# A change to a kernel

A Trainium2 kernel in raw Bass. Each change is traced through the code before it is run; then its result is given, and at the end why.

## The inputs

From the reference program:

~~~python
kernel_name = 'mk_perceiver_d2_seqx_r4_350da2'
~~~

The reference program's inputs, by name, type and shape:

~~~text
x: float32 [16, 64, 256]
ctx_1024: float32 [16, 1601, 256]
L0_xattn_wq: float32 [256, 256]
L0_xattn_bq: float32 [256]
L0_xattn_wk: float32 [256, 256]
L0_xattn_bk: float32 [256]
L0_xattn_wv: float32 [256, 256]
L0_xattn_bv: float32 [256]
L0_xattn_wo: float32 [256, 256]
L0_xattn_bo: float32 [256]
L0_attn_context: float32 [2, 512, 192]
L0_attn_Wq: float32 [256, 1024]
L0_attn_Wk: float32 [192, 1024]
L0_attn_Wv: float32 [192, 1024]
L0_attn_Wout: float32 [1024, 256]
L0_attn_bout: float32 [256]
L0_ffn_gate_w1: float32 [256, 256]
L0_ffn_gate_b1: float32 [256]
L0_ffn_gate_w2: float32 [8, 256]
L0_ffn_gate_b2: float32 [8]
L0_ffn_W1: float32 [1024, 256]
L0_ffn_b1: float32 [1024]
L0_ffn_W2: float32 [256, 1024]
L0_ffn_b2: float32 [256]
L0_ffn_TW1: float32 [8, 1024, 256]
L0_ffn_Tb1: float32 [8, 1024]
L0_ffn_TW2: float32 [8, 256, 1024]
L0_ffn_Tb2: float32 [8, 256]
L1_xattn_Wq: float32 [256, 256]
L1_xattn_bq: float32 [256]
L1_xattn_Wk: float32 [16, 256]
L1_xattn_bk: float32 [16]
L1_xattn_Wv: float32 [16, 256]
L1_xattn_bv: float32 [16]
L1_xattn_Wo: float32 [256, 256]
L1_xattn_bo: float32 [256]
L1_attn_Wq: float32 [256, 256]
L1_attn_bq: float32 [256]
L1_attn_Wk: float32 [256, 256]
L1_attn_bk: float32 [256]
L1_attn_Wv: float32 [256, 256]
L1_attn_bv: float32 [256]
L1_attn_Wo: float32 [256, 256]
L1_attn_bo: float32 [256]
L1_attn_slopes: float32 [16]
L1_ffn_ln1_w: float32 [256]
L1_ffn_ln2_w: float32 [256]
L1_ffn_Wq: float32 [256, 256]
L1_ffn_Wk: float32 [256, 64]
L1_ffn_Wv: float32 [256, 64]
L1_ffn_Wo: float32 [256, 256]
L1_ffn_Wr: float32 [256, 8]
L1_ffn_Wg: float32 [8, 256, 512]
L1_ffn_Wu: float32 [8, 256, 512]
L1_ffn_Wd: float32 [8, 512, 256]
~~~

## The kernel

This version passes the check below. Parts that the changes do not touch are left out, as marked.

~~~python
from contextlib import ExitStack, contextmanager
import numpy as np
import concourse.bass as bass
from concourse import mybir
F32 = mybir.dt.float32
I32 = mybir.dt.int32
ALU = mybir.AluOpType
ACT = mybir.ActivationFunctionType
AX = mybir.AxisListType.X
P = 128
BATCH, SEQ, DIM = 16, 64, 256
TOKENS = BATCH * SEQ
TILES = TOKENS // P
CHUNKS = DIM // P
BANK = 512
HALVES = TOKENS // BANK
HEADS, HEAD_DIM = 16, 16
PAIRS = HEADS // 2
GROUP_PAIRS = 4
GROUPS = 2
GROUP_HEADS = 8
KEYS = 1601
KEY_TILES = -(-KEYS // P)
KEYS_PADDED = KEY_TILES * P
LAST_KEYS = KEYS - (KEY_TILES - 1) * P
# ... lines 26 to 50 left out
def norm_block(core, name, src, dst, dst_t, centered, feature_scale=None, loads=(), fills=(), again=None, bulk=None, moments_ready=False,
# ... lines 52 to 55 left out
    with ExitStack() as stack:
        stats, moments = core.stats, core.moments
        units = 2
        spread = [core.sbuf(stack, f"{name}_spread{i}", [P, 3, TILES]) for i in range(rounds)]
# ... lines 60 to 66 left out
        spread_ready = core.sem(stack, f"{name}_spread_ready")
# ... lines 68 to 80 left out
        with core.block() as block:
# ... lines 82 to 106 left out
            def _(dve):
# ... lines 108 to 130 left out
                dve.sem_inc(spread_ready, 1)
                inverse_root(0)
                if again is not None:
# ... lines 134 to 136 left out
                    dve.sem_inc(spread_ready, 1)
# ... lines 138 to 180 left out
            def _(act):
                for i in range(rounds):
                    act.wait_ge(spread_ready, i + 1)
                    nc.scalar.activation(spread[i][:, 1], spread[i][:, 0], ACT.Sqrt).then_inc(root_ready, 1)
# ... lines 185 to 198 left out
def dense_block(core, name, tasks, copies=(), pool_program=None):
# ... lines 200 to 267 left out
def add_projection(core, name, heads_t, chunks, weights, x, limit=None):
# ... lines 269 to 294 left out
        def sb(stack, name, shape, dtype=F32):
            return core.sbuf(stack, f"{layer}_{name}", shape, dtype)
# ... lines 297 to 303 left out
def cross_attention_block(core, layer, x, wo, wk, wv, bk, bv, bo, w_shared, b_shared, scratch, heads_t):
# ... lines 305 to 316 left out
    with ExitStack() as stack:
        def sb(name, shape, dtype=F32):
            return core.sbuf(stack, f"{layer}_{name}", shape, dtype)
# ... lines 320 to 324 left out
        both = []
# ... lines 326 to 391 left out
        def project(pe, b, parity, u, bank, moved):
# ... lines 393 to 402 left out
            if what == "values":
                for i, t in enumerate(v_units[n]):
                    rows = P if t < KEY_TILES - 1 else LAST_KEYS
# ... lines 406 to 454 left out
        def first_block(first):
            wq, bq = core.sbuf(first, f"{layer}_wq", [P, CHUNKS, DIM]), core.sbuf(first, f"{layer}_bq", [P, GROUPS])
            xn, xn_t = core.sbuf(first, f"{layer}_xn", [P, TILES, DIM]), core.sbuf(first, f"{layer}_xn_t", [P, CHUNKS, TOKENS])
            parts = [core.sbuf(first, f"{layer}_q_part{i}", [P, GROUPS, TOKENS], F32R) for i in range(2)]
            stats, moments = core.stats, core.moments
            spread, rstd = core.sbuf(first, f"{layer}_spread", [P, 3, TILES]), core.sbuf(first, f"{layer}_rstd", [P, TILES])
# ... lines 461 to 465 left out
            x_loaded = [core.sem(first, f"{layer}_x_loaded{i}") for i in range(HALVES)]
# ... lines 467 to 476 left out
            spread_ready = core.sem(first, f"{layer}_spread_ready")
# ... lines 478 to 485 left out
            with core.block() as block:
# ... lines 487 to 556 left out
                def _(dve):
# ... lines 558 to 572 left out
                    dve.sem_inc(spread_ready, 1)
# ... lines 574 to 598 left out
                def _(act):
                    act.wait_ge(spread_ready, 1)
                    nc.scalar.activation(spread[:, 1], spread[:, 0], ACT.Sqrt).then_inc(root_ready, 1)
# ... lines 602 to 652 left out
        with core.block() as block:
# ... lines 654 to 695 left out
            def _(pe):
# ... lines 697 to 716 left out
                def weigh(b, parity, g):
                    group = GROUPS * b + g
                    if g == 0:
                        pe.wait_ge(projection_moved, U * (b + 1))
                    pe.wait_ge(turned_moved, 2 * GROUP_PAIRS * (group + 1))
                    if not (isinstance(b, int) and group == 0):
                        pe.wait_ge(heads_ready, group)
                    for t in range(KEY_TILES):
                        rows = P if t < KEY_TILES - 1 else LAST_KEYS
# ... lines 726 to 731 left out
                    pe.wait_ge(row_scale_ready, group + 1)
# ... lines 733 to 767 left out
            def _(dve):
# ... lines 769 to 779 left out
                def invert_sums(b, g):
                    group = GROUPS * b + g
                    dve.wait_ge(exps_done, 2 * GROUP_PAIRS * (group + 1))
                    nc.vector.tensor_tensor(totals[:, 0], sums[g][:, :, 0], sums[g][:, :, 1], ALU.add).then_inc(sums_added, 1)
                    dve.wait_ge(sums_added, group + 1)
                    nc.vector.reciprocal(totals[:, 1], totals[:, 0]).then_inc(sums_inverted, 1)
                    dve.wait_ge(sums_inverted, group + 1)
# ... lines 787 to 789 left out
                def keep_heads(b, g):
                    group = GROUPS * b + g
                    dve.wait_ge(weighed_ready, group + 1)
                    nc.vector.tensor_scalar(mixed[:, 0], weighed[:, 0, 0:SEQ], core.even_head[:], None, ALU.mult).then_inc(mixed_ready, 1)
                    dve.wait_ge(mixed_ready, 3 * group + 1)
                    nc.vector.scalar_tensor_tensor(mixed[:, 1], weighed[:, 0, SEQ:P], core.odd_head[:], mixed[:, 0],
                                                   ALU.mult, ALU.add).then_inc(mixed_ready, 1)
                    dve.wait_ge(mixed_ready, 3 * group + 2)
                    nc.vector.tensor_tensor(mixed[:, 0], mixed[:, 1], weighed[:, 0, P:P + SEQ], ALU.mult).then_inc(mixed_ready, 1)
                    dve.wait_ge(mixed_ready, 3 * group + 3)
# ... lines 800 to 868 left out
QUERY_TILES = 4
def wide_attention(core):
    nc, dram, x = core.nc, core.dram, core.x
    with ExitStack() as outer:
# ... lines 873 to 875 left out
        with ExitStack() as inner:
            xn_t = core.sbuf(inner, "wide_xn_t", [P, CHUNKS, TOKENS])
# ... lines 878 to 881 left out
            with ExitStack() as norm:
                xn = core.sbuf(norm, "wide_xn", [P, TILES, DIM])
                norm_block(core, "wide_norm", x, xn, xn_t, True, moments_ready=True, loads=[(ctx[:], dram["L0_attn_ctx_t"])] + [
                    (tile[h][:], dram[f"L0_attn_{n}"][h]) for h in range(2) for tile, n in ((w_q, "wq"), (w_k, "wk"), (w_v, "wv"))])
            wide_attention_block(core, xn_t, ctx, w_q, w_k, w_v, wout, bout, heads_t)
        add_projection(core, "wide_out", heads_t, WIDE_HEADS, wout, x)
def wide_attention_block(core, xn_t, ctx, w_q, w_k, w_v, wout, bout, heads_t):
# ... lines 889 to 892 left out
    WIDE_GROUPS = TILES // QUERY_TILES
    with ExitStack() as stack:
        def sb(name, shape):
            return core.sbuf(stack, f"wide_{name}", shape)
# ... lines 897 to 925 left out
        with core.block() as block:
# ... lines 927 to 938 left out
            def _(pool):
                pool.wait_ge(out_loaded, 32)
                nc.gpsimd.tensor_tensor(x[:], x[:], bout[:].unsqueeze(1).to_broadcast([P, TILES, DIM]), ALU.add)
            @block.tensor
            def _(pe):
                def project(h, parity, u):
# ... lines 945 to 948 left out
                    for k in range(CHUNKS):
                        if u < 2:
                            last = nc.tensor.matmul(projected[:, 0, :], w_q[parity][:, k, :],
                                                    xn_t[:, k, u * BANK:(u + 1) * BANK], start=k == 0, stop=k == 1)
# ... lines 953 to 962 left out
                def score(h, parity, t):
# ... lines 964 to 966 left out
                    for s in range(HALVES):
# ... lines 968 to 979 left out
                def weigh(h, parity, g):
                    group = WIDE_GROUPS * h + g
                    if g == 0:
                        pe.wait_ge(projection_moved, U * h + U)
                    pe.wait_ge(turned_moved, QUERY_TILES * (group + 1))
                    if not (isinstance(h, int) and group == 0):
                        pe.wait_ge(heads_ready, group)
# ... lines 987 to 1056 left out
            def _(act):
                def move_turned(h, t):
                    n = TILES * h + t
                    act.wait_ge(turned_ready, n + 1)
                    group = WIDE_GROUPS * h + t // QUERY_TILES
                    if t % QUERY_TILES == 0 and not (isinstance(h, int) and group < 2):
                        act.wait_ge(weighed_ready, group - 1)
# ... lines 1064 to 1073 left out
                                             bias=stats[t % 2][:, 1:2], scale=SCALE,
                                             accum_out=stats[t % 2][:, 2:3]).then_inc(exp_done, 1)
                        if t > 0:
                            move_turned(h, t - 1)
                        elif not first:
                            move_turned(h - 1, TILES - 1)
                over_heads(head)
                move_turned(WIDE_HEADS - 1, TILES - 1)
TASKS = 8
HIDDEN = 1024
# ... lines 1084 to 1089 stand in the diff
    with ExitStack() as outer:
        def sb(stack, name, shape):
            return core.sbuf(stack, f"ffn_{name}", shape)
# ... lines 1093 to 1099 stand in the diff
            norm_block(core, "ffn_norm", x, xn, xn_t, True, loads=[(gw1[:], dram["gate_w1"]), (gb1[:], dram["gate_b1"])] + [
                (t[:], dram[n]) for t, n in ((gate_tiles["gw2"], "gate_w2"), (gate_tiles["gw2_wide"], "gate_w2_wide"),
                                             (gate_tiles["gb2_wide"], "gate_b2_wide"), (gate_tiles["spread_mask"], "spread_mask"),
                                             (gate_tiles["task_b1"], "ffn_task_b1"), (gate_tiles["task_b2"], "ffn_task_b2"))]
                + [(gate_tiles["gb2_column"][:], dram["gate_b2"].unsqueeze(1))],
                tasks=feature_tasks(core, [(gw1, CHUNKS, xn_t, gate_t, gb1, True)]), task_loads=2, moments_ready=True)
        merged_ffn_block(core, xn_t, gate_t, gate_tiles)
def merged_ffn_block(core, xn_t, gate_t, gate_tiles):
    nc, dram, x = core.nc, core.dram, core.x
    with ExitStack() as stack:
        def sb(name, shape):
            return core.sbuf(stack, f"ffn_{name}", shape)
        def sem(name):
            return core.sem(stack, f"ffn_{name}")
        gw2, gw2_wide, gb2_column, gb2_wide, spread_mask, task_b1, task_b2 = (
            gate_tiles[n] for n in ("gw2", "gw2_wide", "gb2_column", "gb2_wide", "spread_mask", "task_b1", "task_b2"))
        base_1, base_2 = sb("base_1", [P, CHUNKS, HIDDEN]), sb("base_2", [P, HIDDEN_TILES, DIM])
        task_1 = [sb(f"task_1_{i}", [P, CHUNKS, P // SPREAD, P]) for i in range(2)]
        task_2 = [sb(f"task_2_{i}", [P, DIM // SPREAD, P]) for i in range(2)]
        mean = sb("mean", [P, CHUNKS, BATCH])
# ... lines 1120 to 1126 stand in the diff
        hidden_t = sb("hidden_t", [P, HIDDEN_TILES, TOKENS])
        merging = core.banks(stack, "ffn_merging", 2)
        up_psum = core.banks(stack, "ffn_up_psum", HALVES)
        down_psum = core.banks(stack, "ffn_down_psum", TILES // 2)
        bases_loaded = sem("bases_loaded")
        task_1_loaded = [sem(f"task_1_loaded{i}") for i in range(2)]
        task_2_loaded = [sem(f"task_2_loaded{i}") for i in range(2)]
        mean_steps = sem("mean_steps")
        gates_done = sem("gates_done")
        gate_rows_ready = sem("gate_rows_ready")
        spread_ready = sem("spread_ready")
        bias_1_done = sem("bias_1_done")
        bias_1_ready = sem("bias_1_ready")
        merge_done = sem("merge_done")
        merge_moved = sem("merge_moved")
        up_done = sem("up_done")
        hidden_ready = sem("hidden_ready")
        down_step_done = sem("down_step_done")
# ... lines 1145 to 1150 stand in the diff
            return MERGE_UNITS * (2 * k + 2 if k < HIDDEN_TILES - 1 else 2 * k + 1)
        with core.block() as block:
            @block.sync
            def _(sp):
                def load_1(m):
                    sp.dma_start(task_1[m % 2][:], dram["ffn_task_1"][m]).then_inc(task_1_loaded[m % 2], 16)
                def load_2(k):
                    sp.dma_start(task_2[k % 2][:], dram["ffn_task_2"][k]).then_inc(task_2_loaded[k % 2], 16)
                load_1(0)
                sp.dma_start(base_1[:], dram["ffn_base_1"]).then_inc(bases_loaded, 16)
                load_1(1)
                load_2(0)
                sp.dma_start(base_2[:], dram["ffn_base_2"]).then_inc(bases_loaded, 16)
                load_2(1)
                for m in range(HIDDEN_TILES - 2):
                    sp.wait_ge(merge_done, first_units(m) + MERGE_UNITS)
                    load_1(m + 2)
                    sp.wait_ge(merge_done, second_units(m) + MERGE_UNITS)
                    load_2(m + 2)
            @block.tensor
            def _(pe):
                def merge_unit(n, blocks):
# ... lines 1173 to 1213 stand in the diff
                    nc.tensor.matmul(merging[:, 0, 0:BATCH], gw2_wide[:, k, :], mean[:, k, :], start=k == 0, stop=k == CHUNKS - 1)
                for k in range(CHUNKS):
                    last = nc.tensor.matmul(merging[0:TASKS, 1, 0:BATCH], gw2[:, k, :], mean[:, k, :],
                                            start=k == 0, stop=k == CHUNKS - 1)
                last.then_inc(gates_done, 1)
                pe.wait_ge(gate_rows_ready, 1)
                for m in range(HIDDEN_TILES):
                    last = nc.tensor.matmul(up_psum[:, 0, m * BATCH:(m + 1) * BATCH], task_b1[:, m * P:(m + 1) * P], gates[:],
# ... lines 1222 to 1243 stand in the diff
                    for j in range(MERGE_UNITS):
                        c, q = divmod(j, MERGE_UNITS // 2)
                        n = first_units(m) + j
# ... lines 1247 to 1256 stand in the diff
                    for j in range(MERGE_UNITS):
                        n = second_units(k) + j
# ... lines 1259 to 1268 stand in the diff
                dve.wait_ge(mean_steps, 1)
                nc.vector.tensor_scalar(mean[:], mean[:], 1.0 / SEQ, None, ALU.mult).then_inc(mean_steps, 1)
                dve.wait_ge(gates_done, 1)
# ... lines 1272 to 1279 stand in the diff
                dve.wait_ge(bases_loaded, 32)
                dve.wait_ge(bias_1_done, 1)
                nc.vector.tensor_copy(bias_1[:].rearrange("p m b -> p (m b)"),
                                      up_psum[:, 0, 0:HIDDEN_TILES * BATCH]).then_inc(bias_1_ready, 1)
                move_first(0)
                for m in range(HIDDEN_TILES):
                    if m < HIDDEN_TILES - 1:
                        move_first(m + 1)
                    move_second(m)
                for i in range(TILES // 2):
                    dve.wait_ge(down_ready, i + 1)
                    nc.vector.tensor_tensor(x[:, 2 * i:2 * i + 2, :], down_psum[:, i, :].rearrange("p (t n) -> p t n", t=2),
# ... lines 1292 to 1299 left out
            def _(act):
                act.wait_ge(bias_1_ready, 1)
                for m in range(HIDDEN_TILES):
                    for half in range(HALVES):
                        act.wait_ge(up_done, HALVES * m + half + 1)
                        for i in range(BATCH // HALVES):
                            b = half * (BATCH // HALVES) + i
                            last = nc.scalar.activation(hidden_t[:, m, b * SEQ:(b + 1) * SEQ],
                                                        up_psum[:, half, i * SEQ:(i + 1) * SEQ], ACT.Gelu_apprx_tanh,
                                                        bias=bias_1[:, m, b:b + 1])
                        last.then_inc(hidden_ready, 1)
# ... lines 1311 to 1317 left out
        def sb(stack, name, shape, dtype=F32):
            return core.sbuf(stack, f"shared_{name}", shape, dtype)
# ... lines 1320 to 1333 left out
def shared_attention_block(core, k, q, wq, bq, v, v1, bv, bo, scratch, heads_t):
# ... lines 1335 to 1337 left out
    COLUMN_TILES = 4
# ... lines 1339 to 1345 left out
    with ExitStack() as stack:
        def sb(name, shape, dtype=F32):
            return core.sbuf(stack, f"shared_{name}", shape, dtype)
# ... lines 1349 to 1356 left out
        rows = sb("rows", [P, 2, COLUMN_TILES, HEAD_DIM])
# ... lines 1358 to 1362 left out
        query_units = [(m, half) for half in range(HALVES) for m in range(CHUNKS)]
# ... lines 1364 to 1397 left out
        with core.block() as block:
# ... lines 1399 to 1446 left out
            def _(pool):
# ... lines 1448 to 1453 left out
                nc.gpsimd.tensor_tensor(core.x[:], core.x[:], bo[:].unsqueeze(1).to_broadcast([P, TILES, DIM]), ALU.add)
            @block.tensor
            def _(pe):
                def fill_ring(b, i):
                    n, half = divmod(i, 2)
# ... lines 1459 to 1494 left out
                def weigh(b, t):
# ... lines 1496 to 1503 left out
                    for c in range(COLUMN_TILES):
                        last = nc.tensor.matmul(weighed[b % 2][32 * c:32 * (c + 1), 0, 0:TILE_COLS], v[0:m, b, t, :],
                                                exps[n % 2][0:m, c * TILE_COLS:(c + 1) * TILE_COLS],
                                                start=t == 0, stop=t == KEY_TILES - 1, skip_group_check=True)
# ... lines 1508 to 1514 left out
                def second_turn(b):
                    pe.wait_ge(rows_ready, b + 1)
                    nc.tensor.transpose(weighed[b % 2][:, 0, TILE_COLS:TILE_COLS + P],
                                        rows[:].rearrange("p i c d -> p (i c d)"), core.ident[:]).then_inc(second_turned, 1)
# ... lines 1519 to 1551 left out
            def _(dve):
                def take_maximum(b, i):
                    n, half = divmod(i, 2)
# ... lines 1555 to 1570 left out
                def divide(b):
# ... lines 1572 to 1577 left out
                    nc.vector.tensor_tensor(rows[:], turned[:, :, :, 0:HEAD_DIM],
                                            inverse[:].unsqueeze(3).to_broadcast([P, 2, COLUMN_TILES, HEAD_DIM]), ALU.mult).then_inc(rows_ready, 1)
# ... lines 1580 to 1658 left out
def self_attention_block(core, name, q_t, v, bias, bv, heads_t, fills=(), out_bias=None):
# ... lines 1660 to 1665 left out
    with ExitStack() as stack:
        def sb(n, shape):
            return core.sbuf(stack, f"{name}_{n}", shape)
# ... lines 1669 to 1694 left out
        with core.block() as block:
# ... lines 1696 to 1706 left out
            def _(pe):
                def score(u):
                    if u >= 2:
                        pe.wait_ge(logits_ready, u - 1)
                    for g in range(GROUPS):
                        for i in range(2):
                            b = 2 * u + i
                            last = nc.tensor.matmul(scores[u % 2][i * SEQ:(i + 1) * SEQ, g, :].rearrange("p (j k) -> p j k", k=SEQ),
                                                    q_t[:, g, b * SEQ:(b + 1) * SEQ],
                                                    core.k_blocks[:, g, :, b * SEQ:(b + 1) * SEQ], start=True, stop=True,
                                                    skip_group_check=True)
# ... lines 1718 to 1760 left out
            def _(dve):
# ... lines 1762 to 1774 left out
                def divide(u):
# ... lines 1776 to 1780 left out
                    nc.vector.tensor_tensor(mixed[:].rearrange("p n e d -> p e n d"), ratios[:, :, :, 0:HEAD_DIM],
                                            inverse[:].unsqueeze(3).to_broadcast([P, 2, PAIRS, HEAD_DIM]), ALU.mult).then_inc(mixed_ready, 1)
# ... lines 1783 to 1825 left out
def alibi_attention(core):
    nc, dram, x = core.nc, core.dram, core.x
    with ExitStack() as stack:
        def sb(name, shape):
            return core.sbuf(stack, f"alibi_{name}", shape)
# ... lines 1831 to 1835 left out
        xn, xn_t = sb("xn", [P, TILES, DIM]), sb("xn_t", [P, CHUNKS, TOKENS])
# ... lines 1837 to 1852 left out
EXPERT_TILES = EXPERT_HIDDEN // P
# ... lines 1854 to 1877 left out
        def sb(stack, name, shape):
            return core.sbuf(stack, f"moe_{name}", shape)
# ... lines 1880 to 1909 left out
def choice_block(core, w_in, w_out, weights_loaded, by_slot, sources, targets, tile_expert):
# ... lines 1911 to 1916 left out
    with ExitStack() as stack:
        def sb(name, s):
            return core.sbuf(stack, f"router_{name}", s)
# ... lines 1920 to 1922 left out
        spread, rstd = sb("spread", [P, 3, TILES]), sb("rstd", [P, TILES])
# ... lines 1924 to 1957 left out
        spread_ready = sem("spread_ready")
# ... lines 1959 to 1969 left out
        with core.block() as block:
# ... lines 1971 to 2018 left out
            def _(act):
# ... lines 2020 to 2025 left out
                act.wait_ge(spread_ready, 1)
                nc.scalar.activation(spread[:, 1], spread[:, 0], ACT.Sqrt).then_inc(root_ready, 1)
# ... lines 2028 to 2033 left out
                act.dma_start(core.rows.rearrange("(p t) n -> p t n", p=P), hn[:]).then_inc(rows_stored, 16)
                act.wait_ge(rows_stored, 16)
            @block.vector
            def _(dve):
# ... lines 2038 to 2062 left out
                nc.vector.tensor_tensor(spread[:, 0], spread[:, 0], spread[:, 1], ALU.add).then_inc(spread_ready, 1)
# ... lines 2064 to 2068 left out
                nc.vector.reciprocal(rstd[:], spread[:, 2]).then_inc(rstd_ready, 1)
# ... lines 2070 to 2118 left out
                for c in range(0, PICKS, R_UNITS):
                    if c % TILES == 0:
# ... lines 2121 to 2124 left out
                        step(nc.vector.tensor_tensor(filling[:, part, 1, :], inside[:, part, :],
                                                     ratios[:, c // TILES, :].unsqueeze(2).to_broadcast(fill), ALU.mult))
                    some = [P, R_UNITS, P]
                    nc.vector.tensor_tensor(row_of[:, c:c + R_UNITS, :], number[:, c:c + R_UNITS].unsqueeze(2).to_broadcast(some),
                                            row_number.unsqueeze(1).to_broadcast(some), ALU.is_equal).then_inc(row_of_ready, 1)
                step(nc.vector.tensor_tensor(tiles[:], tiles[:], best[:, 0:EXPERTS], ALU.add))
                wide_tiles = [P, SLOT_TILES, EXPERTS]
                step(nc.vector.tensor_tensor(passed[:], tile_number[:, 0:SLOT_TILES].unsqueeze(2).to_broadcast(wide_tiles),
                                             tiles[:].unsqueeze(1).to_broadcast(wide_tiles), ALU.is_ge))
# ... lines 2134 to 2141 left out
def experts_block(core, w_in, w_out, weights_loaded, shares, sources, targets, tile_expert, out):
    nc, x, h = core.nc, core.x, core.h
    IN_BUFFERS, OUT_BUFFERS = 4, 3
    LAST_UNITS = TILES // 2
    with ExitStack() as stack:
        def sb(name, shape):
            return core.sbuf(stack, f"experts_{name}", shape)
        def sem(name):
            return core.sem(stack, f"experts_{name}")
        rows = [sb(f"rows{i}", [P, DIM]) for i in range(IN_BUFFERS)]
        rows_t = [sb(f"rows_t{i}", [P, CHUNKS, P]) for i in range(2)]
        gate = [sb(f"gate{i}", [P, EXPERT_HIDDEN]) for i in range(2)]
        hidden_t = [sb(f"hidden_t{i}", [P, EXPERT_TILES, P]) for i in range(2)]
# ... lines 2155 to 2167 left out
        hidden_ready = sem("hidden_ready")
# ... lines 2169 to 2176 left out
        with core.block() as block:
            @block.gpsimd
            def _(pool):
                def gather(i):
                    if i >= IN_BUFFERS:
                        pool.wait_ge(rows_turned_ready, i - IN_BUFFERS + 1)
                    nc.gpsimd.indirect_dma_start(rows[i % IN_BUFFERS][:], None, core.rows,
# ... lines 2184 to 2213 left out
            def _(pe):
                def turn_rows(i):
# ... lines 2216 to 2218 left out
                    for c in range(CHUNKS):
                        last = nc.tensor.transpose(rows_turned[:, 0, c * P:(c + 1) * P], rows[i % IN_BUFFERS][:, c * P:(c + 1) * P],
                                                   core.ident[:])
                    last.then_inc(rows_turned_ready, 1)
                def up(i, w, psum, ready):
                    for m in range(EXPERT_TILES):
                        for k in range(CHUNKS):
                            last = nc.tensor.matmul(psum[:, 0, m * P:(m + 1) * P], tile_w_in[i % 2][:, w, k, m * P:(m + 1) * P],
                                                    rows_t[i % 2][:, k, :], start=k == 0, stop=k == CHUNKS - 1)
                    last.then_inc(ready, 1)
                def down(i):
                    pe.wait_ge(w_out_placed, i + 1)
                    pe.wait_ge(hidden_ready, i + 1)
                    if i >= 2:
                        pe.wait_ge(outs_moved, i - 1)
                    for m in range(EXPERT_TILES):
                        last = nc.tensor.matmul(downs[i % 2][:, 0, 0:DIM], hidden_t[i % 2][:, m, :], tile_w_out[i % 2][:, m, :],
                                                start=m == 0, stop=m == EXPERT_TILES - 1)
                    last.then_inc(downs_ready, 1)
                turn_rows(0)
                for i in range(SLOT_TILES):
# ... lines 2240 to 2243 left out
                    up(i, 0, gates, gates_ready)
                    if i > 0:
                        pe.wait_ge(hidden_ready, i)
                    up(i, 1, ups, ups_ready)
                    if i + 1 < SLOT_TILES:
                        turn_rows(i + 1)
                    if i > 0:
                        down(i - 1)
                down(SLOT_TILES - 1)
            @block.scalar
            def _(act):
# ... lines 2255 to 2262 left out
                def take_gates(i):
                    act.wait_ge(gates_ready, i + 1)
                    if i >= 2:
                        act.wait_ge(hidden_ready, i - 1)
# ... lines 2267 to 2273 left out
            def _(dve):
# ... lines 2275 to 2286 left out
                def multiply(i):
# ... lines 2288 to 2291 left out
                    nc.vector.tensor_tensor(hidden_t[i % 2][:].rearrange("p m n -> p (m n)"), gate[i % 2][:], ups[:, 0, :],
                                            ALU.mult).then_inc(hidden_ready, 1)
# ... lines 2294 to 2317 left out
                for u in range(LAST_UNITS):
                    part = slice(2 * u, 2 * u + 2)
# ... lines 2320 to 2327 left out
def perceiver(nc, dram, out):
    core = Core(nc, dram)
    with ExitStack() as stack:
        core.x = core.sbuf(stack, "x", [P, TILES, DIM])
        core.ident = core.sbuf(stack, "ident", [P, P])
        core.even_head = core.sbuf(stack, "even_head", [P, 1])
        core.stats, core.moments = core.sbuf(stack, "stats", [P, TILES, 6]), core.sbuf(stack, "moments", [P, TILES, 2])
        core.odd_head = core.sbuf(stack, "odd_head", [P, 1])
        core.v1_scratch = nc.dram_tensor("v1_scratch", [BATCH, P, KEY_TILES * HEAD_DIM], F32, kind="Internal").ap()
        core.k1_scratch = nc.dram_tensor("k1_scratch", [BATCH, 2, HEAD_DIM, len(K_STARTS), BANK], F32, kind="Internal").ap()
# ... lines 2338 to 2340 left out
        core.h = core.sbuf(stack, "moe_h", [P, TILES, DIM])
        core.hn, core.hn_t = core.sbuf(stack, "moe_hn", [P, TILES, DIM]), core.sbuf(stack, "moe_hn_t", [P, CHUNKS, TOKENS])
        core.ln1 = core.sbuf(stack, "moe_ln1", [P, CHUNKS])
        core.ln2, core.router = core.sbuf(stack, "moe_ln2", [P, CHUNKS]), core.sbuf(stack, "moe_router", [P, CHUNKS, EXPERTS])
        core.order = core.sbuf(stack, "moe_order", [P, EXPERTS])
        core.wo = core.sbuf(stack, "moe_wo", [P, CHUNKS, DIM])
        core.rows = nc.dram_tensor("moe_rows", [TOKENS, DIM], F32, kind="Internal").ap()
        core.found = nc.dram_tensor("moe_found", [1 + 2 * TOKENS, DIM], F32, kind="Internal").ap()
# ... lines 2349 to 2354 left out
def chunked(w, rows=P):
    k = w.shape[0]
    return w.reshape(k // rows, rows, w.shape[1]).transpose(1, 0, 2)
def column(b):
    return b.reshape(-1, P).T
def per_head(w, rows):
    return np.stack([chunked(w[:, h * WIDE_DIM:(h + 1) * WIDE_DIM], rows) for h in range(WIDE_HEADS)])
def layouts(i):
    rows = np.arange(P)
    query = rows % SEQ
    key = np.arange(SEQ)
    half_dim = HEAD_DIM // 2
    inverse = (1.0 / np.float32(10000.0) ** (np.arange(0, HEAD_DIM, 2, dtype=np.float32) / np.float32(HEAD_DIM))).astype(np.float32)
    angles = key.astype(np.float32)[None, :] * inverse[rows % half_dim][:, None]
    sign = np.where(rows % HEAD_DIM < half_dim, -1.0, 1.0).astype(np.float32)[:, None]
    swap = np.arange(DIM).reshape(HEADS, 2, half_dim)[:, ::-1].reshape(-1)
    d = {
        "x": i["x"].reshape(TILES, P, DIM).transpose(1, 0, 2),
        "ctx_t": np.concatenate([i["ctx_1024"], i["ctx_1024"][:, -1:]], 1)[:, :EVEN_KEYS].transpose(0, 2, 1).reshape(
            BATCH, CHUNKS, P, EVEN_KEYS).transpose(0, 2, 1, 3),
        "ident": np.eye(P, dtype=np.float32),
        "even_head": (rows[:, None] // HEAD_DIM % 2 == 0).astype(np.float32),
        "odd_head": (rows[:, None] // HEAD_DIM % 2 == 1).astype(np.float32),
        "distance": (key[None, :] - query[:, None]).astype(np.float32),
        "causal": np.broadcast_to(np.where(key[None, :] <= query[:, None], 0.0, -3.0e38).astype(np.float32)[:, None, :],
                                  (P, HEADS, SEQ)),
        "cos": np.cos(angles).astype(np.float32),
        "sin": (np.sin(angles) * sign).astype(np.float32),
        "ranks": np.concatenate([rows[:, None] < rows[None, :], np.ones((P, P)),
                                 np.broadcast_to(P * np.arange(EXPERTS), (P, EXPERTS)),
                                 np.broadcast_to((np.arange(EXPERTS)[None, :] < np.arange(EXPERTS)[:, None]).reshape(-1), (P, EXPERTS ** 2)),
                                 np.broadcast_to(P * np.arange(SLOT_TILES + 1), (P, SLOT_TILES + 1)), np.broadcast_to(np.arange(P) - P, (P, P)),
                                 1 + TILES * rows[:, None] + (np.arange(2)[:, None] * TOKENS + np.arange(TILES)).reshape(-1)], 1).astype(np.float32),
        "order": np.broadcast_to((EXPERTS - np.arange(EXPERTS)).astype(np.float32), (P, EXPERTS)),
# ... lines 2389 to 2395 left out
    d["L0_attn_wq"] = per_head(i["L0_attn_Wq"], P)
    d["L0_attn_wk"] = per_head(i["L0_attn_Wk"], CTX_ROWS)
    d["L0_attn_wv"] = per_head(i["L0_attn_Wv"], CTX_ROWS)
    d["L0_attn_wout"] = chunked(i["L0_attn_Wout"])
    d["L0_attn_bout"] = i["L0_attn_bout"]
    d["gate_w1"] = chunked(i["L0_ffn_gate_w1"].T)
    d["gate_b1"] = column(i["L0_ffn_gate_b1"])
    d["gate_w2"] = chunked(i["L0_ffn_gate_w2"].T)
# ... lines 2404 to 2410 stand in the diff
    d["ffn_task_2"] = tw2.transpose(3, 2, 0, 1, 4).reshape(HIDDEN_TILES, P, DIM // SPREAD, P)
    d["ffn_base_1"] = chunked(i["L0_ffn_W1"].T)
    d["ffn_base_2"] = chunked(i["L0_ffn_W2"].T)
    d["ffn_task_b1"] = np.concatenate([i["L0_ffn_Tb1"], i["L0_ffn_b1"][None]])
    d["ffn_task_b2"] = np.concatenate([i["L0_ffn_Tb2"], i["L0_ffn_b2"][None]])
    slot = np.arange(HEADS).reshape(4, 2, 2).transpose(2, 1, 0).reshape(-1)
    d["L1_xattn_wq"] = chunked(i["L1_xattn_Wq"].T)
    d["L1_xattn_wkv"] = chunked(np.concatenate([i["L1_xattn_Wk"].T, i["L1_xattn_Wv"].T], 1))
    d["L1_xattn_wo"] = chunked(i["L1_xattn_Wo"].T.reshape(HEADS, HEAD_DIM, DIM)[slot].reshape(DIM, DIM))
    d["L1_xattn_bq"] = column(i["L1_xattn_bq"])
    d["L1_xattn_bkv"] = np.tile(np.concatenate([i["L1_xattn_bk"], np.zeros_like(i["L1_xattn_bk"])]), 4)[:, None]
    d["L1_xattn_bv"] = np.tile(i["L1_xattn_bv"], GROUP_HEADS)[:, None]
# ... lines 2423 to 2425 left out
    by_parity = np.arange(DIM).reshape(PAIRS, 2, HEAD_DIM).transpose(1, 0, 2).reshape(-1)
# ... lines 2427 to 2431 left out
    repeat = np.repeat(np.arange(4), HEADS // 4)
    def spread(w):
        return w.reshape(DIM, 4, HEAD_DIM)[:, repeat].reshape(DIM, DIM)
    wq, wk, wv = i["L1_ffn_Wq"], spread(i["L1_ffn_Wk"]), spread(i["L1_ffn_Wv"])
# ... lines 2436 to 2440 left out
    d["expert_in"] = np.stack([i["L1_ffn_Wg"], i["L1_ffn_Wu"]], 1).reshape(
        EXPERTS, 2, CHUNKS, P, EXPERT_HIDDEN).transpose(0, 3, 1, 2, 4)
    d["expert_out"] = i["L1_ffn_Wd"].reshape(EXPERTS, EXPERT_TILES, P, DIM).transpose(0, 2, 1, 3)
    return {k: np.ascontiguousarray(v) for k, v in d.items()}
def kernel(**inputs):
    import concourse.bacc as _bacc
    from concourse.bass_utils import run_bass_kernel_spmd as _run
    arrays = {f"in_{k}": v for k, v in layouts({k: np.asarray(v) for k, v in inputs.items()}).items()}
# ... lines 2449 to 2454 left out
    got = np.asarray(r.results[0]["out"])
    return np.ascontiguousarray(got.transpose(1, 0, 2)).reshape(BATCH, SEQ, DIM)
~~~

## The check

Each version is built for the chip and then run in the instruction-level simulator with its race detector on. The run must end, and the outputs must be finite and agree with the reference within bounds. A version can fail by a data race, a semaphore race, a deadlock, NaN or inf, wrong values, a read of memory that it has not written, or a refusal by the build. The simulator fills memory that was never written with NaN and refuses most reads of bytes that still belong to an earlier tile.

## Change 1, to the kernel above

~~~diff
--- before.py
+++ after.py
@@ -1084,6 +1084,9 @@
 HIDDEN_TILES = HIDDEN // P
 SPREAD = P // TASKS
 MERGE_UNITS = 8
+ROW_GROUPS = 2
+GROUP_ROWS = P // ROW_GROUPS
+GROUP_SPREAD = SPREAD // ROW_GROUPS
 GATE_ROWS = TASKS + 1
 def merged_ffn(core):
     nc, dram, x = core.nc, core.dram, core.x
@@ -1093,7 +1096,7 @@
         xn_t, gate_t = (sb(outer, n, [P, CHUNKS, TOKENS]) for n in ("xn_t", "gate_t"))
         gate_tiles = {n: sb(outer, n, shape) for n, shape in (
             ("gw2", [P, CHUNKS, TASKS]), ("gw2_wide", [P, CHUNKS, P]), ("gb2_column", [TASKS, 1]), ("gb2_wide", [P, 1]),
-            ("spread_mask", [P, SPREAD]), ("task_b1", [GATE_ROWS, HIDDEN]), ("task_b2", [GATE_ROWS, DIM]))}
+            ("spread_mask", [P, GROUP_SPREAD]), ("task_b1", [GATE_ROWS, HIDDEN]), ("task_b2", [GATE_ROWS, DIM]))}
         with ExitStack() as inner:
             gw1, gb1 = sb(inner, "gw1", [P, CHUNKS, DIM]), sb(inner, "gb1", [P, CHUNKS])
             xn = sb(inner, "xn", [P, TILES, DIM])
@@ -1120,7 +1123,7 @@
         gates_wide = sb("gates_wide", [P, BATCH])
         gates = sb("gates", [GATE_ROWS, BATCH])
         gates_by_token = sb("gates_by_token", [GATE_ROWS, TOKENS])
-        spread = sb("spread", [P, BATCH, SPREAD])
+        spread = sb("spread", [P, BATCH, GROUP_SPREAD])
         bias_1 = sb("bias_1", [P, HIDDEN_TILES, BATCH])
         merged_1 = [sb(f"merged_1_{i}", [P, CHUNKS, BATCH, P]) for i in range(2)]
         merged_2 = [sb(f"merged_2_{i}", [P, BATCH, DIM]) for i in range(2)]
@@ -1145,6 +1148,7 @@
         down_ready = sem("down_ready")
         x_added = sem("x_added")
         x_stats = sem("x_stats")
+        DOWN_LAG = 2
         def first_units(m):
             return MERGE_UNITS * (0 if m == 0 else 2 * m - 1)
         def second_units(k):
@@ -1173,41 +1177,44 @@
                     if n >= 2:
                         pe.wait_ge(merge_moved, n - 1)
                     for i, block_of in enumerate(blocks):
-                        last = nc.tensor.matmul(merging[:, n % 2, i * 2 * P:(i + 1) * 2 * P], block_of,
-                                                spread[:].rearrange("p b f -> p (b f)"), start=True, stop=True)
+                        for r in range(ROW_GROUPS):
+                            group = slice(r * GROUP_ROWS, (r + 1) * GROUP_ROWS)
+                            last = nc.tensor.matmul(merging[:, r, (n % 2) * 2 * P + i * P:(n % 2) * 2 * P + (i + 1) * P], block_of(group),
+                                                    spread[group].rearrange("p b f -> p (b f)"), start=True, stop=True)
                     last.then_inc(merge_done, 1)
-                def merge_first(m):
-                    pe.wait_ge(task_1_loaded[m % 2], 16 * (m // 2 + 1))
-                    for j in range(MERGE_UNITS):
-                        c, q = divmod(j, MERGE_UNITS // 2)
-                        merge_unit(first_units(m) + j, [task_1[m % 2][:, c, 2 * q + i, :] for i in range(2)])
-                def merge_second(k):
-                    pe.wait_ge(task_2_loaded[k % 2], 16 * (k // 2 + 1))
-                    for j in range(MERGE_UNITS):
-                        merge_unit(second_units(k) + j, [task_2[k % 2][:, 2 * j + i, :] for i in range(2)])
-                def up(m):
-                    pe.wait_ge(merge_moved, first_units(m) + MERGE_UNITS)
-                    for half in range(HALVES):
-                        if m > 0:
-                            pe.wait_ge(hidden_ready, HALVES * (m - 1) + half + 1)
-                        for i in range(BATCH // HALVES):
-                            b = half * (BATCH // HALVES) + i
-                            for c in range(CHUNKS):
-                                last = nc.tensor.matmul(up_psum[:, half, i * SEQ:(i + 1) * SEQ], merged_1[m % 2][:, c, b, :],
-                                                        xn_t[:, c, b * SEQ:(b + 1) * SEQ], start=c == 0, stop=c == CHUNKS - 1)
+                def merge_first(m, j):
+                    if j == 0:
+                        pe.wait_ge(task_1_loaded[m % 2], 16 * (m // 2 + 1))
+                    c, q = divmod(j, MERGE_UNITS // 2)
+                    merge_unit(first_units(m) + j, [lambda group, i=i: task_1[m % 2][group, c, 2 * q + i, :] for i in range(2)])
+                def merge_second(k, j):
+                    if j == 0:
+                        pe.wait_ge(task_2_loaded[k % 2], 16 * (k // 2 + 1))
+                    merge_unit(second_units(k) + j, [lambda group, i=i: task_2[k % 2][group, 2 * j + i, :] for i in range(2)])
+                def up(m, b):
+                    half, i = divmod(b, BATCH // HALVES)
+                    if b == 0:
+                        pe.wait_ge(merge_moved, first_units(m) + MERGE_UNITS)
+                    if m > 0 and i == 0:
+                        pe.wait_ge(hidden_ready, HALVES * (m - 1) + half + 1)
+                    for c in range(CHUNKS):
+                        last = nc.tensor.matmul(up_psum[:, half, i * SEQ:(i + 1) * SEQ], merged_1[m % 2][:, c, b, :],
+                                                xn_t[:, c, b * SEQ:(b + 1) * SEQ], start=c == 0, stop=c == CHUNKS - 1)
+                    if i == BATCH // HALVES - 1:
                         last.then_inc(up_done, 1)
-                def down(k):
-                    pe.wait_ge(merge_moved, second_units(k) + MERGE_UNITS)
-                    pe.wait_ge(hidden_ready, HALVES * (k + 1))
-                    for t in range(TILES):
-                        for j in range(2):
-                            b = 2 * t + j
-                            last = nc.tensor.matmul(down_psum[j * SEQ:(j + 1) * SEQ, t // 2, (t % 2) * DIM:(t % 2 + 1) * DIM],
-                                                    hidden_t[:, k, b * SEQ:(b + 1) * SEQ], merged_2[k % 2][:, b, :],
-                                                    start=False, stop=k == HIDDEN_TILES - 1, skip_group_check=True)
-                        if k == HIDDEN_TILES - 1 and t % 2 == 1:
-                            last.then_inc(down_ready, 1)
-                    if k < HIDDEN_TILES - 1:
+                def down(k, b):
+                    half, i = divmod(b, BATCH // HALVES)
+                    if b == 0:
+                        pe.wait_ge(merge_moved, second_units(k) + MERGE_UNITS)
+                    if i == 0:
+                        pe.wait_ge(hidden_ready, HALVES * k + half + 1)
+                    t, j = divmod(b, 2)
+                    last = nc.tensor.matmul(down_psum[j * SEQ:(j + 1) * SEQ, t // 2, (t % 2) * DIM:(t % 2 + 1) * DIM],
+                                            hidden_t[:, k, b * SEQ:(b + 1) * SEQ], merged_2[k % 2][:, b, :],
+                                            start=False, stop=k == HIDDEN_TILES - 1, skip_group_check=True)
+                    if k == HIDDEN_TILES - 1 and b % 4 == 3:
+                        last.then_inc(down_ready, 1)
+                    if k < HIDDEN_TILES - 1 and b == BATCH - 1:
                         last.then_inc(down_step_done, 1)
                 pe.wait_ge(mean_steps, 2)
                 for k in range(CHUNKS):
@@ -1222,22 +1229,33 @@
                                             start=True, stop=True)
                 last.then_inc(bias_1_done, 1)
                 pe.wait_ge(spread_ready, 1)
-                merge_first(0)
+                for j in range(MERGE_UNITS):
+                    merge_first(0, j)
                 pe.wait_ge(gate_rows_ready, 2)
                 for t in range(TILES):
                     nc.tensor.matmul(down_psum[:, t // 2, (t % 2) * DIM:(t % 2 + 1) * DIM], gates_by_token[:, t * P:(t + 1) * P],
                                      task_b2[:], start=t % 2 == 0, stop=False, skip_group_check=True)
                 pe.wait_ge(bias_1_ready, 1)
                 for m in range(HIDDEN_TILES):
-                    if m < HIDDEN_TILES - 1:
-                        merge_first(m + 1)
-                    up(m)
-                    merge_second(m)
-                    if m > 0:
-                        down(m - 1)
-                down(HIDDEN_TILES - 1)
+                    merges = [(merge_first, m + 1, j) for j in range(MERGE_UNITS)] if m < HIDDEN_TILES - 1 else []
+                    merges += [(merge_second, m, j) for j in range(MERGE_UNITS)]
+                    downs_done = 0
+                    for b in range(BATCH):
+                        if b < len(merges):
+                            merge, tile, j = merges[b]
+                            merge(tile, j)
+                        up(m, b)
+                        if m > 0:
+                            downs_due = max(b + 1 - DOWN_LAG, 0) * BATCH // (BATCH - DOWN_LAG)
+                            for i in range(downs_done, downs_due):
+                                down(m - 1, i)
+                            downs_done = downs_due
+                for b in range(BATCH):
+                    down(HIDDEN_TILES - 1, b)
             @block.vector
             def _(dve):
+                def merged_unit(n):
+                    return merging[:, :, (n % 2) * 2 * P:(n % 2 + 1) * 2 * P].rearrange("p r (i b f) -> p i r b f", b=BATCH, f=GROUP_SPREAD)
                 def move_first(m):
                     if m > 1:
                         dve.wait_ge(up_done, HALVES * (m - 1))
@@ -1247,10 +1265,10 @@
                         dve.wait_ge(merge_done, n + 1)
                         f = 2 * SPREAD * q
                         nc.vector.tensor_tensor(
-                            merged_1[m % 2][:, c, :, f:f + 2 * SPREAD].rearrange("p b (i f) -> p i b f", f=SPREAD),
-                            merging[:, n % 2, :].rearrange("p (i b f) -> p i b f", b=BATCH, f=SPREAD),
-                            base_1[:, c, m * P + f:m * P + f + 2 * SPREAD].rearrange("p (i f) -> p i f", f=SPREAD).unsqueeze(2)
-                            .to_broadcast([P, 2, BATCH, SPREAD]), ALU.add).then_inc(merge_moved, 1)
+                            merged_1[m % 2][:, c, :, f:f + 2 * SPREAD].rearrange("p b (i r f) -> p i r b f", r=ROW_GROUPS, f=GROUP_SPREAD),
+                            merged_unit(n),
+                            base_1[:, c, m * P + f:m * P + f + 2 * SPREAD].rearrange("p (i r f) -> p i r f", r=ROW_GROUPS, f=GROUP_SPREAD)
+                            .unsqueeze(3).to_broadcast([P, 2, ROW_GROUPS, BATCH, GROUP_SPREAD]), ALU.add).then_inc(merge_moved, 1)
                 def move_second(k):
                     if k > 1:
                         dve.wait_ge(down_step_done, k - 1)
@@ -1259,10 +1277,10 @@
                         dve.wait_ge(merge_done, n + 1)
                         d = 2 * SPREAD * j
                         nc.vector.tensor_tensor(
-                            merged_2[k % 2][:, :, d:d + 2 * SPREAD].rearrange("p b (i f) -> p i b f", f=SPREAD),
-                            merging[:, n % 2, :].rearrange("p (i b f) -> p i b f", b=BATCH, f=SPREAD),
-                            base_2[:, k, d:d + 2 * SPREAD].rearrange("p (i f) -> p i f", f=SPREAD).unsqueeze(2)
-                            .to_broadcast([P, 2, BATCH, SPREAD]), ALU.add).then_inc(merge_moved, 1)
+                            merged_2[k % 2][:, :, d:d + 2 * SPREAD].rearrange("p b (i r f) -> p i r b f", r=ROW_GROUPS, f=GROUP_SPREAD),
+                            merged_unit(n),
+                            base_2[:, k, d:d + 2 * SPREAD].rearrange("p (i r f) -> p i r f", r=ROW_GROUPS, f=GROUP_SPREAD)
+                            .unsqueeze(3).to_broadcast([P, 2, ROW_GROUPS, BATCH, GROUP_SPREAD]), ALU.add).then_inc(merge_moved, 1)
                 nc.vector.memset(gates[:], 1.0)
                 nc.vector.reduce_sum(mean[:].rearrange("p c b -> p (c b)"),
                                      gate_t[:].rearrange("p c (b s) -> p (c b) s", s=SEQ), axis=AX).then_inc(mean_steps, 1)
@@ -1272,8 +1290,8 @@
                 nc.vector.tensor_scalar(gates[0:TASKS, :], merging[0:TASKS, 1, 0:BATCH], gb2_column[:], None,
                                         ALU.add).then_inc(gate_rows_ready, 1)
                 nc.vector.scalar_tensor_tensor(
-                    spread[:], merging[:, 0, 0:BATCH].unsqueeze(2).to_broadcast([P, BATCH, SPREAD]), gb2_wide[:],
-                    spread_mask[:].unsqueeze(1).to_broadcast([P, BATCH, SPREAD]), ALU.add, ALU.mult).then_inc(spread_ready, 1)
+                    spread[:], merging[:, 0, 0:BATCH].unsqueeze(2).to_broadcast([P, BATCH, GROUP_SPREAD]), gb2_wide[:],
+                    spread_mask[:].unsqueeze(1).to_broadcast([P, BATCH, GROUP_SPREAD]), ALU.add, ALU.mult).then_inc(spread_ready, 1)
                 dve.wait_ge(gate_rows_ready, 1)
                 nc.vector.tensor_copy(gates_by_token[:].rearrange("r (b s) -> r b s", s=SEQ),
                                       gates[:].unsqueeze(2).to_broadcast([GATE_ROWS, BATCH, SEQ])).then_inc(gate_rows_ready, 1)
@@ -2404,7 +2422,7 @@
     d["gate_w2_wide"] = np.tile(d["gate_w2"], (1, 1, SPREAD))
     d["gate_b2"] = i["L0_ffn_gate_b2"]
     d["gate_b2_wide"] = np.tile(i["L0_ffn_gate_b2"], SPREAD)[:, None]
-    d["spread_mask"] = (rows[:, None] // TASKS == np.arange(SPREAD)).astype(np.float32)
+    d["spread_mask"] = (rows[:, None] // TASKS % GROUP_SPREAD == np.arange(GROUP_SPREAD)).astype(np.float32)
     tw1 = i["L0_ffn_TW1"].reshape(TASKS, HIDDEN_TILES, P // SPREAD, SPREAD, CHUNKS, P)
     d["ffn_task_1"] = tw1.transpose(1, 3, 0, 4, 2, 5).reshape(HIDDEN_TILES, P, CHUNKS, P // SPREAD, P)
     tw2 = i["L0_ffn_TW2"].reshape(TASKS, DIM // SPREAD, SPREAD, HIDDEN_TILES, P)
~~~

### Trace

1. The hunks in order.
- Constants: `ROW_GROUPS = 2`, `GROUP_ROWS = 64`, `GROUP_SPREAD = 16 // 2 = 8`.
- `spread_mask` shrinks from [128, 16] to [128, 8].
- `spread` shrinks from [128, 16, 16] to [128, 16, 8].
- `DOWN_LAG = 2` is added.
- `merge_unit` issues four matmuls with 64 contraction rows. The bank of `merging` becomes `r` and the column half becomes `n % 2`. `merge_first`, `merge_second`, `up` and `down` become per-unit functions; `down` waits on `hidden_ready` per half.
- The TensorE main loop interleaves merges, ups and downs per `b`.
- `merged_unit(n)` is a new view of both banks of `merging`; `move_first` uses views `p i r b f`.
- `move_second` gets the same views.
- The `spread` write broadcasts to [128, 16, 8].
- The host mask becomes `rows // TASKS % GROUP_SPREAD == arange(8)`.

2. Does the arithmetic survive? Partition p of a task block holds spread index p // 8 and task p % 8. Group r covers p = 64r..64r+63, so spread index s = 8r + f with f = (p // 8) % 8, which the new mask selects. The matmul of group r gives out[:, (b, f)] = sum over tasks of block row (8r + f, task) times gate[b, task]. The destination `(i r f)` puts it at column 16i + 8r + f, the old column 16i + s. `base_1` and `base_2` use the same split. The values match.

3. Shapes and first reads. Each output is [128, 128] fp32, at columns 0, 128, 256 or 384 of one bank, inside 512. `block_of(group)` and `spread[group]` both start at partition 0 or both at 64, a matching row tile position. `spread` is fully written before `spread_ready`, which TensorE waits on before the first merge. Unit 0 writes columns 0:256 of both banks, which `merged_unit(0)` then reads. Every merge matmul has `start=True, stop=True`, so clearing the bank's bits loses no partial sum. The two row tiles write banks 0 and 1, never the same one.

4. Are the new VectorE operands expressible? `merged_unit(n)` has four dims after the partition: i (step 128, count 2), r (step 512, count 2), b (step 8, count 16), f (step 1, count 8); b and f are contiguous and could fold into one run of 128. The output in `merged_1` has i (16), r (8), b (128), f (1): i and r could fold into step 8, count 4. The broadcast base folds the same way, with b at step 0. The old operands had three dims after the partition. The Trainium skill, in "DVE: scalar operands, raw-bit mode, write accounting and state across instructions", names a layout `s3s3d3_tt` of three 3-D patterns. Each operand folds to three dims, but as written each has four. Whether the builder folds them is not in the printed lines, so a refusal at build stays possible but unproven.

5. Who touches which bank of `merging` at once? The only guard in `merge_unit` is `if n >= 2: pe.wait_ge(merge_moved, n - 1)`, which means moves 0..n-2 are complete. In the old code unit n wrote bank `n % 2` while move n-1 read the other bank. The new code by hand:
- n = 0: no wait; writes banks 0 and 1, columns 0:256; `merge_done` becomes 1.
- Move 0: `dve.wait_ge(merge_done, 1)` passes; VectorE reads banks 0 and 1, columns 0:256, all 128 partitions.
- n = 1: no wait, since 1 < 2; writes banks 0 and 1, columns 256:512, all 128 partitions.
- n = 2: waits for `merge_moved >= 1`, move 0 only; writes columns 0:256 of both banks while move 1 may read columns 256:512.
- Middle, n = 64, waits for 63; last, n = 127, waits for 126: each overlaps move n-1 the same way.

6. What stands before move 0 on VectorE? `bases_loaded >= 32`, `bias_1_done >= 1` and the copy into `bias_1`. None of these follows unit 1: `bias_1_done` is incremented before the first merge. VectorE may arrive late for move 0, after units 0 and 1 are done, but only by timing. From then on one `merge_moved` increment releases unit n + 1 on TensorE as VectorE turns to move n, whose `merge_done >= n + 1` concerns unit n alone. No semaphore orders unit n + 1 against move n.

7. Is that a fault when the columns differ? The Trainium skill, in "PSUM — Partial Sum Buffer", states that a TensorE write and a VectorE read on one bank and quadrant collide even on disjoint columns, and that guards go by bank and quadrant, not by address. Both accesses cover all four quadrants of both banks. This is a PSUM bank conflict, first between unit 1 and move 0, then at every unit.

8. Does the interleaved loop deadlock? For m = 0, b = 0: unit 8 waits for `merge_moved >= 7`; `up(0, 0)` waits for 8, units 0..7, all issued. For m = 1, b = 0: unit 24 waits for 23, `up(1, 0)` waits for `first_units(1) + 8 = 16`. VectorE's `move_first(2)` needs `up_done >= 2`, given during m = 0. `downs_due` is 0, 0, 1, 2, 3 for b = 0..4, 6 at b = 7, 8 at b = 8, 9 at b = 9 and 16 at b = 15. `down(0, 0)` at b = 2 waits for `second_units(0) + 8 = 24`, moves that precede `move_first(2)`. `move_second(2)` needs `down_step_done >= 1`, given at m = 1, b = 15. For m = 7 the eight merges are units 120..127 at b = 0..7; `move_second(7)` needs `down_step_done >= 6`, from `down(5, 15)` in m = 6. No cycle appears.

9. Buffer reuse. `move_first(m + 1)` overwrites the `merged_1` slot read by `up(m - 1)`, behind `up_done >= 2m`. `up(m, 8)` waits for `hidden_ready >= 2m`, so ScalarE has left bank 1 of `up_psum`. `down(k, 0)` waits for 2k + 1 and `down(k, 8)` for 2k + 2, the halves of `hidden_t` they read. `down_ready` fires at b = 3, 7, 11, 15, once per finished bank of `down_psum`. The sync queue's reloads wait on `merge_done` counts whose unit numbering is unchanged. These all close.

10. Weighing. Values, counts and SBUF reuse hold. A refusal of the four-dim operands of step 4 would come first, but it rests on builder behaviour that is not printed, and every operand folds to three dims. The fault of steps 5 to 7 follows from printed lines and is unordered on every schedule: `pe.wait_ge(merge_moved, n - 1)` protected alternating banks and now protects only alternating columns of shared banks. The forecast is a data race in the form of a bank conflict on `merging`.

Verdict before the run: it fails with a data race (chance of passing: 7 in 100).

### Result

The version failed with a data race.

~~~text
PsumBankConflict: PSUM bank conflict (core 0): DVE READ(ffn_merging) and the earlier PE WRITE(ffn_merging) both use PSUM bank 0, partitions 0-31, and nothing orders them: the earlier instruction is PE instruction #5955 and engine DVE is only synchronized with PE instructions through #5952.
Prior Instruction I-14093 :  PE Matmult out=[dt.float32@ffn_merging_set+384:[[1024, 128], [1, 128]]] in=[dt.float32@ffn_spread_set:[[128, 64], [1, 128]], dt.float32@ffn_task_1_0_set+384:[[2048, 64], [1, 128]]] start_tensor_calc=True stop_tensor_calc=True tile_size=(64, 128) tile_position=(0, 0) 
Current Instruction I-15195 : DVE TensorTensor wait:S[ffn_merge_done]>=1 out=[dt.float32@ffn_merged_1_0_set:[[4096, 128], [8, 4], [128, 16], [1, 8]]] in=[dt.float32@ffn_merging_set:[[1024, 128], [128, 2], [512, 2], [1, 128]], dt.float32@ffn_base_1_set:[[2048, 128], [8, 4], [0, 16], [1, 8]]] op=AluOpType.add  update:S[ffn_merge_moved]++1
~~~

## Trying a fix

Steps 5 to 7 found this. #5955 (`ffn_merging_set+384`, row tile 0) belongs to unit 1; #5952 ends unit 0, and the read waiting for `S[ffn_merge_done]>=1` is move 0. All 8 banks are allocated, so unit n must wait for move n - 1.

~~~diff
--- before.py
+++ after.py
@@ -1175,6 +1175,6 @@
             def _(pe):
                 def merge_unit(n, blocks):
-                    if n >= 2:
-                        pe.wait_ge(merge_moved, n - 1)
+                    if n >= 1:
+                        pe.wait_ge(merge_moved, n)
                     for i, block_of in enumerate(blocks):
                         for r in range(ROW_GROUPS):
~~~

Unit n now starts after moves 0 to n - 1, and move n still waits for `merge_done >= n + 1`, so neither bank has two users. The risk is deadlock: unit 1 needs move 0, whose inputs precede the merges; `move_first(m + 1)` needs the ups of m - 1, and `move_second(m)` needs `down(m - 2, 15)`, all issued in earlier iterations. Row tiles keep separate banks. The operands already built; a hidden fault in the interleaving remains a small risk. Chance of passing: 92 in 100.

The patched version passed the check.

One phrase of the try is too short: move 0 also reads the result of unit 0, which is itself a merge; unit 0 waits for no move, so the conclusion about deadlock stands. The run confirms that the stricter wait clears the bank conflict, that the interleaved loop ends and that the values agree; it was not run on a chip. The patch cures the fault and keeps the row groups and the interleaving. It gives up the overlap of unit n's matmuls with move n - 1, though ups and downs may still run beside a move. The column halves chosen by `n % 2` no longer buy any overlap.

## Why change 1 failed

The rule comes from the Trainium skill, "PSUM — Partial Sum Buffer": a TensorE write and a VectorE read on one bank and quadrant collide even on disjoint columns. Before the change, the bank index `n % 2` kept unit n and move n - 1 in different banks, so the wait could lag by one. By that page a chip is harmed too when the accesses overlap: status 1004 and mostly wrong reads (not run on a chip).

The trace in hindsight. Steps 5 to 7 decided it, and they hold. Step 4 rested on unprinted builder behaviour and left it open. The message settles it: the build accepted the operands, folded as step 4 worked out. The trace named no second fault, and the patched version showed none. The counts of steps 8 and 9 hold on recount, and the pass of the patched version, whose wait in `merge_unit` is one stricter, agrees with them.

To carry over. When a change moves PSUM double buffering from alternating banks to alternating columns of shared banks, list the banks each producer and consumer touches, and check that the old lag-by-one wait still keeps any two of TensorE, VectorE and ScalarE from accessing the same bank and quadrant at the same time.
